# A change to a kernel

A Trainium2 kernel in raw Bass. Each change is traced through the code before it is run; then its result is given, and at the end why.

## The inputs

The reference program's inputs, by name, type and shape:

~~~text
x: float32 [2, 512, 512]
ctx_2048: float32 [2, 1024, 512]
mask_BxS2_bk0: bool [2, 1024]
mask_BxS2_ff1: float32 [2, 1024]
L0_attn_Wq: float32 [512, 512]
L0_attn_Wk: float32 [512, 512]
L0_attn_Wv: float32 [512, 512]
L0_attn_Wo: float32 [512, 512]
L0_ffn_gate_weight: float32 [16, 512]
L0_ffn_e_score_correction_bias: float32 [16]
L0_ffn_gate_proj: float32 [16, 352, 512]
L0_ffn_up_proj: float32 [16, 352, 512]
L0_ffn_down_proj: float32 [16, 512, 352]
L0_ffn_shared_gate_w: float32 [704, 512]
L0_ffn_shared_up_w: float32 [704, 512]
L0_ffn_shared_down_w: float32 [512, 704]
L1_attn_w_in: float32 [3072, 512]
L1_attn_w_out: float32 [512, 2048]
L1_attn_rms_w: float32 [512]
L1_xattn_Wq: float32 [512, 512]
L1_xattn_bq: float32 [512]
L1_xattn_Wk: float32 [512, 512]
L1_xattn_bk: float32 [512]
L1_xattn_Wv: float32 [512, 512]
L1_xattn_bv: float32 [512]
L1_xattn_Wqf: float32 [64, 32]
L1_xattn_Wkf: float32 [64, 32]
L1_xattn_Wo: float32 [512, 512]
L1_xattn_bo: float32 [512]
L1_ffn_w_shared1: float32 [512, 352]
L1_ffn_w_shared2: float32 [352, 512]
L1_ffn_w1: float32 [8, 512, 352]
L1_ffn_w2: float32 [8, 352, 512]
L1_ffn_w_router: float32 [512, 8]
~~~

## The kernel

This version passes the check below. Parts that the changes do not touch are left out, as marked.

~~~python
from contextlib import ExitStack
import concourse.bass as bass
from concourse import mybir
F32 = mybir.dt.float32
F32R = mybir.dt.float32r
BF16 = mybir.dt.bfloat16
I32 = mybir.dt.int32
U8 = mybir.dt.uint8
ALU = mybir.AluOpType
ACT = mybir.ActivationFunctionType
AX = mybir.AxisListType
P = 128
B, T, D = 2, 512, 512
NTOK = B * T
NT = NTOK // P
TT = T // P
KD = D // P
SC = 1024
CT = SC // P
# ... lines 20 to 25 left out
class Signal:
    def __init__(self, sem):
        self.sem, self.value, self.by, self.planned, self.raised = sem, {}, {}, 0, {}
    def plan(self, key, by=1):
        assert key not in self.value, key
        self.planned += by
        self.value[key], self.by[key] = self.planned, by
    def after(self, *key):
        return self.sem, self.value[key]
    def up(self, *key):
        step = 16 if self.by[key] >= 16 else 1
        self.raised[key] = self.raised.get(key, 0) + step
        assert self.raised[key] <= self.by[key], key
        return self.sem, step
class Chain:
    def __init__(self, sem):
        self.sem, self.n = sem, 0
    def up(self):
        self.n += 1
        return self.sem, 1
    def now(self):
        return self.sem, self.n
class Kernel:
    def __init__(self, nc, t, ctx):
        self.nc, self.t, self.ctx = nc, t, ctx
        self.pe, self.act, self.dve, self.pool, self.sp = nc.tensor, nc.scalar, nc.vector, nc.gpsimd, nc.sync
        self.signals = {}
        self.d = Chain(ctx.enter_context(nc.semaphore("dve_chain")))
        self.g = Chain(ctx.enter_context(nc.semaphore("pool_chain")))
        self.bank = [ctx.enter_context(nc.psum_tensor(f"bank{i}", [P, 512], F32)) for i in range(8)]
    def event(self, name, stage=""):
# ... lines 57 to 62 left out
        self.ones, self.earlier = self.sb("ones", [P], BF16), self.sb("earlier", [P], BF16)
# ... lines 64 to 102 left out
    def sb(self, name, shape, dt=F32, scope=None):
        return (scope or self.ctx).enter_context(self.nc.sbuf_tensor(name, [P] + list(shape), dt))
# ... lines 105 to 111 left out
def low_part(dve, lo, src, hi, scale=None, bias=None):
    hi = hi.bitcast(F32)
    if bias is not None:
        return dve.scalar_tensor_tensor(out=lo, in0=src, scalar=bias, in1=hi, op0=ALU.add, op1=ALU.subtract)
    if scale is not None:
        return dve.scalar_tensor_tensor(out=lo, in0=src, scalar=scale, in1=hi, op0=ALU.mult, op1=ALU.subtract)
    return dve.tensor_tensor(lo, src, hi, ALU.subtract)
class Norm:
    def __init__(self, k, name, sb, y=None, rms=None, banks=None):
        self.k, self.name, self.rms, self.banks = k, name, rms, banks or [i % 4 for i in range(NT)]
        n, self.roots = NT, 1 if rms is None else 2
        self.stats, self.moments, self.var = k.stats, sb("moments", [n]), sb("var", [self.roots * n])
        self.inverse, self.u = sb("inv", [self.roots * n]), sb("u", [self.roots * n])
        self.inv = self.inverse[:, (self.roots - 1) * n:]
        self.y = [sb(f"y{i}", [D])[:, :] for i in range(4)] if y is None else y
        self.slots = min(n, len(self.y))
        self.s_y, self.s_t, self.s_hi, self.s_lo = (k.event(f"n_{x}") for x in ("y", "t", "hi", "lo"))
        self.s_shift, self.s_x, self.s_w = k.event("shift", "n"), k.event("moved", "n"), k.event("rms", "n")
        for i in range(n):
            for s in (self.s_y, self.s_t, self.s_hi, self.s_lo):
                s.plan((name, i))
        if rms is not None:
            self.w, self.ln, self.shift = sb("w", [KD]), sb("ln", [n]), sb("shift", [n])
            self.s_shift.plan((name,))
            self.s_x.plan((name,))
            self.s_w.plan((name,), 16)
# ... lines 138 to 285 left out
class Attention:
# ... lines 287 to 293 left out
    def __init__(self, k, name, w_qkv, w_out, heads, qtiles, hd, rotary=None, rms=None):
# ... lines 295 to 298 left out
        sb = lambda nm, shape, dt=F32: k.sb(f"{name}_{nm}", shape, dt, s)
        self.kt, self.vt, self.wt = qtiles, qtiles + 1, qtiles + 2
        self.WH, self.WL = sb("WH", [2 * qtiles + 2, KD, P], F32R), sb("WL", [2 * qtiles + 2, KD, P], F32R)
        self.raw = sb("raw", [2, KD, P])
# ... lines 303 to 312 left out
        self.top, self.total, self.inv = (sb(x, [self.SLOTS, 4]) for x in ("top", "total", "inv"))
# ... lines 314 to 320 left out
        self.queries = [qtiles - 1] + list(range(qtiles - 1))
# ... lines 322 to 370 left out
    def plan(self):
        k, N = self.k, self.name
        sig = lambda x: k.event(x, "a")
# ... lines 374 to 377 left out
        self.s_proj, self.s_vt, self.s_s, self.s_tp, self.s_av, self.s_out = map(sig, (
            "proj", "vt", "s", "tp", "av", "out"))
        self.s_whi, self.s_hi, self.s_vev, self.s_vhi, self.s_ex, self.s_phi, self.s_ohi, self.s_rhi = map(
            sig, ("whi", "hi", "vev", "vhi", "ex", "phi", "ohi", "rhi"))
# ... lines 382 to 401 left out
        freed, ring, self.staged = [[], []], 0, {}
# ... lines 403 to 462 left out
        up, dn = slice(0, hd), slice(hd, P)
# ... lines 464 to 471 left out
        e, N = self.k.sp, self.name
# ... lines 473 to 518 left out
        e, N = self.k.pool, self.name
# ... lines 520 to 557 left out
        e, N = self.k.pool, self.name
# ... lines 559 to 562 left out
        e, N = self.k.act, self.name
# ... lines 564 to 603 left out
        e, N = self.k.act, self.name
# ... lines 605 to 613 left out
        e, N = self.k.act, self.name
# ... lines 615 to 620 left out
        e, N = self.k.act, self.name
# ... lines 622 to 649 left out
        e, N, X = self.k.dve, self.name, self.k.X
# ... lines 651 to 701 left out
        e, N, s = self.k.dve, self.name, self.slot[x]
# ... lines 703 to 709 left out
        e, N, X = self.k.dve, self.name, self.k.X
# ... lines 711 to 739 left out
        e, N = self.k.pe, self.name
# ... lines 741 to 759 left out
        e, N, Q = self.k.pe, self.name, self.qtiles
# ... lines 761 to 799 left out
        e, N = self.k.pe, self.name
# ... lines 801 to 823 left out
        e, N, sl = self.k.pe, self.name, m % self.SLOTS
# ... lines 825 to 839 left out
        e, N = self.k.pe, self.name
# ... lines 841 to 861 left out
class Memory:
    HALF = CT // 2
    def __init__(self, k, ctxT, ctx_rows, mask):
        self.k, self.ctxT, self.rows, self.mask = k, ctxT, ctx_rows, mask
        self.scale = float(D) ** -0.5
        self.scope = s = ExitStack()
        sb = lambda nm, shape, dt=F32: k.sb(f"m_{nm}", shape, dt, s)
        self.craw, self.rraw = k.craw, sb("rraw", [CT, D])
        self.CH, self.CL = sb("CH", [KD, SC], F32R), sb("CL", [KD, SC], F32R)
        self.RH, self.RL = sb("RH", [CT, D], F32R), sb("RL", [CT, D], F32R)
        self.ma, self.mf = sb("ma", [B, SC], U8), sb("mf", [SC])
        self.mb, self.valid, self.ones = sb("mb", [B, SC], BF16), sb("valid", [B]), sb("ones", [P], BF16)
        self.E = [sb(f"E{i}", [SC]) for i in range(2)]
        self.PH, self.PL = [sb(f"PH{i}", [SC], F32R) for i in range(2)], [sb(f"PL{i}", [SC], F32R) for i in range(2)]
        self.top, self.total = sb("top", [NT, 2]), sb("total", [NT, 2])
        self.nb, self.inv = sb("nb", [NT]), sb("inv", [NT])
        self.norm = Norm(k, "m", lambda nm, shape: sb(f"n_{nm}", shape), banks=list(range(NT)))
        sig = lambda x: k.event(x, "m")
        self.s_mask, self.s_c0, self.s_c1, self.s_r = map(sig, ("mask", "c0", "c1", "r"))
        self.s_ones, self.s_mf, self.s_mb, self.s_clo_pool, self.s_rlo_pool = map(
            sig, ("ones", "mf", "mb", "clo_pool", "rlo_pool"))
        self.s_valid, self.s_clo_dve, self.s_rlo_dve = map(sig, ("valid", "clo_dve", "rlo"))
        self.s_chi, self.s_rhi, self.s_phi, self.s_ex = map(sig, ("chi", "rhi", "phi", "ex"))
        self.s_s, self.s_tp, self.s_out = map(sig, ("s", "tp", "out"))
        self.s_nb, self.s_plo, self.s_x = map(sig, ("nb", "plo", "x"))
        self.s_mask.plan((), 32)
        self.s_ones.plan(())
        for b in range(B):
            if b:
                self.s_c0.plan((b,), 16)
                self.s_c1.plan((b,), 16)
            self.s_r.plan((b,), 16)
            for s_ in (self.s_mf, self.s_mb, self.s_valid):
                s_.plan((b,))
            for kk in range(KD):
                self.s_chi.plan((b, kk))
                (self.s_clo_dve if self.on_dve(b, kk) else self.s_clo_pool).plan((b, kk))
            for c in range(CT):
                self.s_rhi.plan((b, c))
                (self.s_rlo_dve if c % 2 else self.s_rlo_pool).plan((b, c))
        for i in range(NT):
            for h in range(2):
                for s_ in (self.s_s, self.s_tp, self.s_phi, self.s_plo):
                    s_.plan((i, h))
                self.s_ex.plan((i, h))
            for s_ in (self.s_out, self.s_nb, self.s_x):
                s_.plan((i,))
    def on_dve(self, b, kk):
        return b == 1 and kk % 2 == 0
    def sp(self, entry):
# ... lines 912 to 916 left out
        for b in range(B):
            if b:
                e.wait_ge(*self.s_clo_pool.after(0, KD - 1))
                e.dma_start(self.craw[:, 0:2, :], self.ctxT[b, :, 0:2, :]).then_inc(*self.s_c0.up(b))
                e.dma_start(self.craw[:, 2:4, :], self.ctxT[b, :, 2:4, :]).then_inc(*self.s_c1.up(b))
            if b:
                e.wait_ge(*self.s_rlo_pool.after(0, CT - 2))
                e.wait_ge(*self.s_rlo_dve.after(0, CT - 1))
            e.dma_start(self.rraw[:, :, :], self.rows[b]).then_inc(*self.s_r.up(b))
# ... lines 926 to 947 left out
    def _context_low(self, e, b, which, event):
        for kk in which:
            e.wait_ge(*self.s_chi.after(b, kk))
            low_part(e, self.CL[:, kk, :], self.craw[:, kk, :], self.CH[:, kk, :]).then_inc(*event.up(b, kk))
    def _rows_low(self, e, b, which, event):
        for c in which:
            e.wait_ge(*self.s_rhi.after(b, c))
            low_part(e, self.RL[:, c, :], self.rraw[:, c, :], self.RH[:, c, :]).then_inc(*event.up(b, c))
    def act(self, entry):
# ... lines 957 to 964 left out
        for n in range(NT + 2):
            if n == TT:
                self._context_high(1)
            if 1 <= n <= NT:
                i = n - 1
                for h in range(2):
# ... lines 971 to 973 left out
                    e.activation(self.PH[i % 2][:, h * 512:h * 512 + 512], self.k.bank[4 + h][:, :], ACT.Copy).then_inc(
# ... lines 975 to 977 left out
            if n < NT:
# ... lines 979 to 981 left out
                for h in range(2):
                    e.activation(self.E[n % 2][:, h * 512:h * 512 + 512], self.k.bank[(2 * n + h) % 4][:, :], ACT.Exp,
                                 bias=self.nb[:, n:n + 1], scale=self.scale,
                                 accum_out=self.total[:, n, h:h + 1]).then_inc(*self.s_ex.up(n, h))
    def _context_high(self, b):
        e = self.k.act
        if b:
            e.wait_ge(*self.s_s.after(b * TT - 1, 1))
        for kk in range(KD):
# ... lines 991 to 994 left out
            e.activation(self.CH[:, kk, :], self.craw[:, kk, :], ACT.Copy).then_inc(*self.s_chi.up(b, kk))
    def _rows_high(self, b):
# ... lines 997 to 1000 left out
        for c in range(CT):
            e.activation(self.RH[:, c, :], self.rraw[:, c, :], ACT.Copy).then_inc(*self.s_rhi.up(b, c))
# ... lines 1003 to 1033 left out
    def _dve_top(self, n):
        e, d, nb = self.k.dve, self.k.d, self.nb[:, n:n + 1]
        for h in range(2):
            e.wait_ge(*self.s_s.after(n, h))
            e.tensor_reduce(self.top[:, n, h:h + 1], self.k.bank[(2 * n + h) % 4][:, :], AX.X, ALU.max).then_inc(*d.up())
        e.wait_ge(*d.now())
        e.tensor_reduce(nb, self.top[:, n, :], AX.X, ALU.max, negate=True).then_inc(*d.up())
        e.wait_ge(*d.now())
        e.tensor_scalar(nb, nb, self.scale, None, ALU.mult).then_inc(*self.s_nb.up(n))
    def _dve_weights(self, i):
        e, d, inv = self.k.dve, self.k.d, self.inv[:, i:i + 1]
        for h in range(2):
            a = slice(h * 512, h * 512 + 512)
            e.wait_ge(*self.s_phi.after(i, h))
            low_part(e, self.PL[i % 2][:, a], self.k.bank[4 + h][:, :], self.PH[i % 2][:, a]).then_inc(*self.s_plo.up(i, h))
# ... lines 1049 to 1088 left out
    def _pe_out(self, i, emptied):
        e, b, bk = self.k.pe, i // TT, 6 + i % 2
        if i % TT == 0:
            e.wait_ge(*self.s_rlo_pool.after(b, CT - 2))
            e.wait_ge(*self.s_rlo_dve.after(b, CT - 1))
# ... lines 1094 to 1096 left out
        product(e, self.k.bank[bk][:, :], [(self.PH[i % 2][:, c * P:(c + 1) * P], self.PL[i % 2][:, c * P:(c + 1) * P])
                                           for c in range(CT)],
                [(self.RH[:, c, :], self.RL[:, c, :]) for c in range(CT)]).then_inc(*self.s_out.up(i))
# ... lines 1100 to 1111 left out
    def _pe_scores(self, i, emptied):
        e, b, ts = self.k.pe, i // TT, slice(i * P, i * P + P)
        if i % TT == 0:
            e.wait_ge(*self.s_clo_pool.after(b, KD - 1))
            if b == 1:
                e.wait_ge(*self.s_clo_dve.after(b, 2))
        for h in range(2):
# ... lines 1119 to 1122 left out
                    [(self.CH[:, kk, a], self.CL[:, kk, a]) for kk in range(KD)], last=False)
            if i % TT == 0 and h == 0:
                e.wait_ge(*self.s_mb.after(b))
# ... lines 1126 to 1138 stand in the diff
        sb = lambda nm, shape, dt=F32: k.sb(f"{name}_{nm}", shape, dt, s)
        self.sb = sb
# ... lines 1141 to 1147 stand in the diff
        spare = [raw[:, a:a + D] for a in range(0, KD * cols - D + 1, D)] + [self.draw[:, c, :] for c in range(3)]
        self.back = [self.rows, spare + [sb(f"back{i}", [D])[:, :] for i in range(len(spare), NT)]]
        xb, ob = sb("xb", [self.XB * D]), sb("ob", [self.OB * D])
        self.xb, self.ob = ([x[:, i * D:(i + 1) * D] for i in range(n)] for x, n in ((xb, self.XB), (ob, self.OB)))
        self.scratch, self.taken = {"early": xb, "late": ob}, {"early": 0, "late": 0}
        self.XH, self.XL = sb("XH", [KD, P], F32R), sb("XL", [KD, P], F32R)
        self.gate = sb("gate", [INNER])
        self.HH, self.HL = sb("HH", [3, P], F32R), sb("HL", [3, P], F32R)
        self.rw, self.RH, self.RL = sb("rw", [KD, R]), sb("rh", [KD, R], F32R), sb("rl", [KD, R], F32R)
        self.bs, self.sc, self.den = sb("bs", [R]), sb("sc", [NT, R]), sb("den", [NT])
        self.chosen = sb("chosen", [NT + 1, R], BF16)
        self.idx = sb("idx", [top, NT], mybir.dt.uint32)
        self.wj = sb("wj", [top, NT])
        self.owner, self.ends = sb("owner", [64], mybir.dt.int32), sb("ends", [R + 2], mybir.dt.int32)
        self.norm = Norm(k, name, lambda nm, shape: sb(f"n_{nm}", shape), self.rows)
        self.steps = [("shared", 0, i) for i in range(NT)] + [("routed", None, i) for i in range(self.NR)] + [
            ("shared", x, i) for x in range(1, shared) for i in range(NT)]
        self.first, self.last = NT, NT + self.NR - 1
        self.groups = 4 if bias is not None else 1
        self.experts = [0] + [shared + g * (R // self.groups) + x for x in range(R // self.groups)
                              for g in range(self.groups)] + list(range(1, shared))
        self.plan()
# ... lines 1170 to 1173 left out
        at = self.taken[where]
# ... lines 1175 to 1188 left out
    def in_turn(self, a):
        return a.rearrange("p t (g s) -> p t s g", g=self.groups)
    def turns(self, a):
        return a.rearrange("p t (s g) -> p t s g", g=self.groups)
    def plan(self):
        k, N = self.k, self.name
        sig = lambda x: k.event(x, "f")
        self.s_router, self.s_bias = sig("router"), sig("bias")
# ... lines 1197 to 1203 stand in the diff
        self.s_got = [[sig(f"got{x}_{i}") for i in range(NT)] for x in range(2)]
        self.s_passed = sig("passed")
        self.s_rlo, self.s_shifted, self.s_chosen, self.s_place, self.s_idx, self.s_owner, self.s_ends = map(
            sig, ("rlo", "shifted", "chosen", "place", "idx", "owner", "ends"))
        self.s_xlo, self.s_hid, self.s_htlo, self.s_ev, self.s_x = map(sig, ("xlo", "hid", "htlo", "ev", "x"))
        self.s_across, self.s_turned = sig("across"), sig("turned")
        self.s_logits, self.s_pos, self.s_xt, self.s_g, self.s_u, self.s_ht, self.s_out = map(
            sig, ("logits", "pos", "xt", "g", "u", "ht", "out"))
        self.s_router.plan((N,), 16)
        if self.bias is not None:
# ... lines 1214 to 1216 left out
        for s_ in (self.s_rhi, self.s_rlo, self.s_logits, self.s_prob, self.s_chosen, self.s_pos, self.s_place,
                   self.s_owner, self.s_ends):
            s_.plan((N,))
# ... lines 1220 to 1232 stand in the diff
        for w in range(self.UB + 1, W + 1):
            self.s_passed.plan((N, w))
            if w == (W - 1 if self.shared > 1 else min(self.R - self.top + 4, W)):
                self.s_passed.plan((N, "early", 0))
            if w == (W - 1 if self.shared > 1 else W):
                self.s_passed.plan((N, "early", 1))
        for j in range(self.top):
# ... lines 1240 to 1258 left out
        self.ahead = 2 if self.shared > 1 else 0
        first = min(2, self.top)
        self.order = [(j, i) for j in range(first) for i in range(NT)] + [
            (j, i) for b in range(B) for j in range(first, self.top) for i in range(b * TT, b * TT + TT)]
        self.adds = [x for x in self.order if x[0] >= self.ahead]
        for j, i in self.adds:
# ... lines 1265 to 1273 stand in the diff
        e.dma_start(self.rw[:, :, :], self.router.rearrange("(k p) n -> p k n", p=P)).then_inc(*self.s_router.up(N))
        if self.bias is not None:
            e.dma_start(self.bs[:, :], self.bias.rearrange("(a n) -> a n", a=1).broadcast_to([P, self.R])).then_inc(
                *self.s_bias.up(N))
        for n in range(self.first - 2, self.last + 3):
            i = n + 2 - self.first
            if i < self.NR:
                if i < self.top:
# ... lines 1282 to 1291 left out
    def sp_landed(self):
        e, N = self.k.sp, self.name
        e.wait_ge(*self.s_ev.after(N, self.last))
        for t in range(self.OB):
            i = self.NR - self.OB + t
            e.wait_ge(*self.s_kept[i % self.OB].after(N, i))
# ... lines 1298 to 1312 stand in the diff
        m.then_inc(*self.s_dlo.up(N, 0))
        self._load_down(1)
        for w in (1, 2):
            self._up(w)
            self._down(w)
        for j in range(self.top):
# ... lines 1319 to 1321 left out
            for i in range(NT):
                e.indirect_dma_start(out=self.k.table[0:self.NR * P, :],
                                     out_offset=bass.IndirectOffsetOnAxis(ap=self.idx[:, j, i:i + 1], axis=0),
                                     in_=self.rows[i], in_offset=None).then_inc(*self.s_sent[j].up(N))
# ... lines 1326 to 1358 left out
    def _gather_early(self, j):
        e, N, W = self.k.pool, self.name, len(self.experts)
        if j:
            e.wait_ge(*self.s_ulo.after(N, W - 1))
            e.wait_ge(*self.s_dlo.after(N, W - 1))
        reg = self.k.pool_registers[4]
        self._load_bounded(e, self.k.pool_loaded[0:1], [reg], self.ends[0:1, self.R + j:self.R + j + 1])
        e.wait_ge(self.s_ev.sem, reg)
        e.sem_inc(*self.s_passed.up(N, "early", j))
# ... lines 1368 to 1371 left out
        for reg, x in zip(to, loaded):
# ... lines 1373 to 1382 left out
    def _gather(self, j, i):
        self.k.pool.indirect_dma_start(
            out=self.back[j % 2][i], out_offset=None, in_=self.k.table[0:self.NR * P, :],
            in_offset=bass.IndirectOffsetOnAxis(ap=self.idx[:, j, i:i + 1], axis=0)).then_inc(
# ... lines 1387 to 1389 left out
    def _load_up(self, w):
        e, N = self.k.pool, self.name
        if w:
            e.wait_ge(*self.s_ulo.after(N, w - 1))
        e.dma_start(self.uraw[:, :, :], self.w_up[self.experts[w]]).then_inc(*self.s_up.up(N, w))
# ... lines 1395 to 1397 left out
    def _load_down(self, w):
        e, N, x = self.k.pool, self.name, self.experts[w]
        if w:
            e.wait_ge(*self.s_dlo.after(N, w - 1))
        e.dma_start(self.draw[:, 0:2, :], self.w_down[x, 0:256, :].rearrange("(k p) n -> p k n", p=P)).then_inc(
            *self.s_down.up(N, w))
        e.dma_start(self.draw[0:96, 2, :], self.w_down[x, 256:INNER, :]).then_inc(*self.s_down.up(N, w))
    def _up(self, w):
        e, N, b = self.k.pool, self.name, self.buffer(w)
        e.wait_ge(*self.s_up.after(N, w))
        e.tensor_copy(self.UH[:, b, :, :], self.uraw[:, :, :]).then_inc(*self.s_uhi.up(N, w))
        e.wait_ge(*self.s_uhi.after(N, w))
        low_part(e, self.UL[:, b, :, :], self.uraw[:, :, :], self.UH[:, b, :, :]).then_inc(*self.s_ulo.up(N, w))
        if w + 1 < len(self.experts):
            self._load_up(w + 1)
    def _down(self, w):
        e, N, b = self.k.pool, self.name, self.down_buffer(w)
# ... lines 1415 to 1417 left out
        m.then_inc(*self.s_dhi.up(N, w))
        e.wait_ge(*self.s_dhi.after(N, w))
        for half in self.halves():
            m = self._down_low(w, half)
        m.then_inc(*self.s_dlo.up(N, w))
        if w + 1 < len(self.experts):
            self._load_down(w + 1)
    def act(self, entry):
        e, N, bank = self.k.act, self.name, self.k.bank
        e.wait_ge(*entry)
        e.wait_ge(*self.s_router.after(N))
        e.activation(self.RH[:, :, :], self.rw[:, :, :], ACT.Copy).then_inc(*self.s_rhi.up(N))
        self.norm.act(then=self._act_first)
        self._act_logits(1)
        if self.bias is not None:
            e.wait_ge(*self.s_logits.after(N))
            e.activation(self.sc[:, :, :], self._logits(), ACT.Sigmoid).then_inc(*self.s_prob.up(N))
        else:
            e.wait_ge(*self.s_shifted.after(N))
            e.activation(self.sc[:, :, :], self.sc[:, :, :], ACT.Exp).then_inc(*self.s_prob.up(N))
# ... lines 1438 to 1452 left out
    def _act_logits(self, b):
        e, N = self.k.act, self.name
        e.wait_ge(*self.s_across.after(N, b))
        e.activation(self.ob[b][0:self.R, :], self.k.bank[4 + b][0:self.R, :], ACT.Copy).then_inc(*self.s_turned.up(N, b))
    def _act_rows(self, i):
        e, N = self.k.act, self.name
        e.wait_ge(*self.s_xt.after(N, i))
        if i >= 1:
            e.wait_ge(*(self.s_u if self.gated else self.s_g).after(N, self.first + i - 1))
# ... lines 1462 to 1471 stand in the diff
            e.wait_ge(*self.s_down.after(N, 0))
            ps, ks = self.halves()[i - KD]
            e.activation(self.DH[ps, db, ks, :], self.draw[ps, ks, :], ACT.Copy).then_inc(*self.s_dhi_act.up(N, i - KD))
# ... lines 1475 to 1479 left out
    def dve(self, entry):
        e, N, X, bank = self.k.dve, self.name, self.k.X, self.k.bank
        e.wait_ge(*entry)
        e.wait_ge(*self.s_rhi.after(N))
        low_part(e, self.RL[:, :, :], self.rw[:, :, :], self.RH[:, :, :]).then_inc(*self.s_rlo.up(N))
        e.memset(self.chosen[:, NT, :], 0.0).then_inc(*self.k.d.up())
        self.norm.dve()
# ... lines 1487 to 1494 stand in the diff
                self._dve_rows(0)
            if n < len(self.steps) and self.gated:
                e.wait_ge(*self.s_gate.after(N, n))
# ... lines 1498 to 1521 left out
    def _some(self, steps, n):
        for _ in range(n):
            next(steps, None)
    def _dve_rows(self, i):
        e, N = self.k.dve, self.name
# ... lines 1527 to 1530 left out
        e, N, X = self.k.dve, self.name, self.k.X
# ... lines 1532 to 1543 left out
        e, N, X = self.k.dve, self.name, self.k.X
# ... lines 1545 to 1552 left out
    def _ranks(self, v, same, before, ge, top):
# ... lines 1554 to 1569 left out
        e.tensor_scalar(before, before, 0.5 - top, None, ALU.is_ge).then_inc(*d.up())
# ... lines 1571 to 1576 left out
    def _largest(self, v, above):
        e, d, R, top = self.k.dve, self.k.d, self.R, self.top
        best, nth, both = self.banked(0, 384, [NT, 8]), self.banked(7, 256, [NT, R]), self.banked(7, 384, [NT, R])
        of, equal = self.scratched("of", "early", [NT]), self.scratched("equal", "early", [NT, R])
        each = lambda a: a.rearrange("p (t a) -> p t a", a=1).broadcast_to([P, NT, R])
        e.wait_ge(*d.now())
        for i in range(NT):
            e.max(out=best[:, i, :], in_=v[:, i, :]).then_inc(*d.up())
            yield
        least = best[:, :, top - 1:top].broadcast_to([P, NT, R])
        e.wait_ge(*d.now())
        e.tensor_tensor(above, v, least, ALU.is_gt).then_inc(*d.up())
        yield
        e.tensor_tensor(equal, v, least, ALU.is_equal).then_inc(*d.up())
        yield
        e.wait_ge(*d.now())
        e.tensor_reduce(of, above, AX.X, ALU.add).then_inc(*d.up())
        yield
        self._sums(nth, equal)
        yield
        e.wait_ge(*d.now())
        e.tensor_tensor(nth, nth, each(of), ALU.add).then_inc(*d.up())
        yield
        e.wait_ge(*d.now())
# ... lines 1601 to 1609 stand in the diff
        late = lambda name, shape: self.scratched(name, "late", shape)
        den, sc, lg = self.den[:, :], self.sc[:, :, :], self._logits()
        each = lambda a: a.rearrange("p (t a) -> p t a", a=1).broadcast_to([P, NT, R])
        self.go, chosen = self.banked(7, P, [NT, R]), early("chosen", [NT, R])
        e.wait_ge(*self.s_logits.after(N))
        e.memset(self.go, 1.0).then_inc(*d.up())
        yield
        e.wait_ge(*d.now())
        e.memset(self.go[:, :, 0:1], 0.0).then_inc(*d.up())
        yield
        kept = self.taken["early"]
        if self.bias is not None:
            G, TOPG, factor = self.groups, 2, 2.5
            S_ = R // G
            bs, cb, gb = self.banked(0, 144, [R]), self.banked(0, 160, [NT, R]), self.banked(0, 288, [NT, G])
            ch, pair, gs = early("ch", [NT, R]), early("pair", [NT * G, 6]), early("gs", [NT, G])
            gt, before = early("gt", [NT * G, S_]), self.banked(0, 320, [NT, G])
            ge = [early(f"ge{i}", [NT, G]) for i in range(2)]
            e.wait_ge(*self.s_bias.after(N))
            e.tensor_copy(bs, self.bs[:, :]).then_inc(*d.up())
            yield
            e.wait_ge(*self.s_prob.after(N))
            e.wait_ge(*d.now())
            for to in (cb, ch):
                e.tensor_tensor(to, sc, bs.rearrange("p (a r) -> p a r", a=1).broadcast_to([P, NT, R]),
                                ALU.add).then_inc(*d.up())
                yield
            flat = lambda a: a.rearrange("p t (g s) -> p (t g) s", g=G)
# ... lines 1638 to 1647 left out
            group = yield from self._ranks(gs, gb, before, ge, TOPG)
            gf = group.rearrange("p t g -> p (t g)")
            e.wait_ge(*d.now())
# ... lines 1651 to 1657 stand in the diff
            e.wait_ge(*self.s_logits.after(N))
            e.tensor_reduce(mx, lg, AX.X, ALU.max).then_inc(*d.up())
            yield
            e.wait_ge(*d.now())
            e.tensor_tensor(sc, lg, each(mx), ALU.subtract).then_inc(*self.s_shifted.up(N))
            yield
            e.wait_ge(*self.s_prob.after(N))
            rest = self.banked(0, 144, [NT])
            e.tensor_reduce(rest, sc, AX.X, ALU.add).then_inc(*d.up())
            yield
            e.wait_ge(*d.now())
            e.reciprocal(rest, rest).then_inc(*d.up())
            yield
# ... lines 1671 to 1683 stand in the diff
        self._sums(nth, mine)
        yield
        order = late("order", [NT, R])
        e.wait_ge(*d.now())
        e.tensor_tensor(order, nth, mine, ALU.mult).then_inc(*d.up())
        yield
        more, tiles, below = early("more", [R, 7]), self.banked(0, 480, [R]), early("below", [R, R])
        end, before, place = late("end", [R]), early("before", [R]), late("place", [NT, R])
# ... lines 1692 to 1733 left out
        e.tensor_tensor(self.turns(share), self.in_turn(sc), self.turns(mine), ALU.mult).then_inc(*d.up())
# ... lines 1735 to 1761 left out
    def _tables(self, end, ones, count):
        e, d, N, R, NR = self.k.dve, self.k.d, self.name, self.R, self.NR
        past = ones[:, :, :].rearrange("p n r -> p (n r)").bitcast(BF16).rearrange("p (n r) -> p n r", r=R)
        e.tensor_scalar(self.ends[0:1, 0:R], end[0:1, :], float(self.s_out.value[N, NT - 1]), None, ALU.add).then_inc(
# ... lines 1766 to 1785 left out
    def pe(self, entry):
        e, N, bank = self.k.pe, self.name, self.k.bank
# ... lines 1788 to 1792 left out
        emptied.update({4 + b: self.s_turned.after(N, b) for b in range(B)})
        emptied[7] = self.s_place.after(N)
        at = {}
        for n in range(len(self.steps) + 1):
            if n == self.first:
                self._pe_down(n - 1, at, emptied)
# ... lines 1799 to 1805 stand in the diff
            if n >= 1 and n != self.first:
                self._pe_down(n - 1, at, emptied)
            if n < len(self.steps):
                e.wait_ge(*(self.s_hid if self.gated else self.s_gate).after(N, n))
                e.wait_ge(*emptied[1])
                for c, (r0, rows) in enumerate(ITILES):
                    m = e.transpose(bank[1][0:rows, c * P:(c + 1) * P], self.gate[:, r0:r0 + rows], self.k.ident[:, :])
# ... lines 1813 to 1815 left out
        e, N = self.k.pe, self.name
# ... lines 1817 to 1824 left out
        e, N, R = self.k.pe, self.name, self.R
# ... lines 1826 to 1833 left out
    def _pe_turn_logits(self, b):
        e, N, R = self.k.pe, self.name, self.R
# ... lines 1836 to 1839 left out
        if b == B - 1:
            m.then_inc(*self.s_logits.up(N))
    def _pe_places(self, emptied):
        e, N, R = self.k.pe, self.name, self.R
# ... lines 1844 to 1846 left out
        e.wait_ge(*self.s_chosen.after(N))
# ... lines 1848 to 1851 left out
        e.matmul(out, self.k.ones[:, :], self.chosen[:, NT:, :].broadcast_to([P, NT + 1, R]), start=False, stop=True).then_inc(*self.s_pos.up(N))
        emptied[0] = self.s_place.after(N)
    def _weights_at(self, n, at):
        e, N = self.k.pe, self.name
        kind, x, i = self.steps[n]
        if kind == "shared":
            w = 0 if x == 0 else len(self.experts) - 1
            if i == 0:
                e.wait_ge(*self.s_ulo.after(N, w))
# ... lines 1861 to 1865 left out
        if i % 8 == 0:
            m = min(8, self.NR - i)
            self._load_bounded(e, self.k.pe_loaded[0:m], self.k.pe_registers[i // 8 % 2][0:m], self.owner[0:1, i:i + m])
# ... lines 1869 to 1875 stand in the diff
        self._weights_at(n, at)
        buf = at[n][1]
        if kind == "shared":
# ... lines 1879 to 1891 left out
    def _pe_down(self, n, at, emptied):
        e, N, bk = self.k.pe, self.name, self.out_bank(n)
        kind, x, i = self.steps[n]
        reg, _, buf = at[n]
        if reg is None:
            if i == 0:
                e.wait_ge(*self.s_dlo.after(N, 0 if x == 0 else len(self.experts) - 1))
        else:
            e.wait_ge(self.s_dlo.sem, reg)
# ... lines 1901 to 1904 left out
        product(e, self.k.bank[bk][:, :], [(self.HH[0:rows, c, :], self.HL[0:rows, c, :])
                                           for c, (_, rows) in enumerate(ITILES)],
                [(flat(self.DH[0:rows, buf, c, :]), flat(self.DL[0:rows, buf, c, :]))
                 for c, (_, rows) in enumerate(ITILES)]).then_inc(*self.s_out.up(N, n))
# ... lines 1909 to 1914 left out
class Linear:
    HN, HD, FD = 16, 32, 64
    G, VA, NP = P // 32, 33, 8
    PAIRS = {5: (0, 1, 2), 6: (3, 4, 5), 7: (6, 7)}
    def __init__(self, k, t, free):
        self.k, self.t, self.free = k, t, free
        HN, HD, FD, VA, NP = self.HN, self.HD, self.FD, self.VA, self.NP
        self.scope = s = ExitStack()
        sb = lambda nm, shape, dt=F32: k.sb(f"lin_{nm}", shape, dt, s)
# ... lines 1924 to 1930 left out
        self.raw = sb("raw", [KD, D])
# ... lines 1932 to 1952 left out
        sig = lambda x: k.event(x, "l")
        self.s_w, self.s_small, self.s_fr, self.s_ctx, self.s_am, self.s_bo = map(
            sig, ("w", "small", "fr", "ctx", "am", "bo"))
        self.s_frz, self.s_zero, self.s_flo, self.s_wlo_pool, self.s_clo_pool = map(
            sig, ("frz", "zero", "flo", "wlo", "clo_pool"))
# ... lines 1958 to 1960 left out
        self.s_wlo_dve, self.s_clo_dve, self.s_klo, self.s_v, self.s_kf, self.s_vlo, self.s_kflo = map(
            sig, ("wlo_dve", "clo_dve", "lo", "v", "kf", "vlo", "kflo"))
# ... lines 1963 to 1965 left out
        self.s_q, self.s_qf, self.s_read, self.s_ot, self.s_out = map(sig, ("g", "u", "s", "ot", "out"))
# ... lines 1967 to 2017 left out
    def weights(self, x, kk, a):
# ... lines 2019 to 2030 left out
    def sp(self, entry):
# ... lines 2032 to 2046 left out
        for b in range(B):
            for h in range(2):
# ... lines 2049 to 2052 left out
                if h == 0:
                    if b:
                        e.wait_ge(*self.s_kf.after(b - 1, CT - 1, 1))
# ... lines 2056 to 2068 left out
    def pool(self, entry):
# ... lines 2070 to 2079 left out
        for x in "kq":
            e.wait_ge(*self.s_fhi.after(x))
            low_part(e, self.F[x][1][:, :], self.FR[x][:, :], self.F[x][0][:, :]).then_inc(*self.s_flo.up(x))
# ... lines 2083 to 2092 left out
    def _weights_low(self, e, x, event):
        for kk in range(KD):
            if self.on_pool(x, kk) == (event is self.s_wlo_pool):
                e.wait_ge(*self.s_whi.after(x, kk))
                hi, lo = self.weights(x, kk, slice(0, D))
                low_part(e, lo, self.raws(x)[:, kk, :], hi).then_inc(*event.up(x, kk))
    def _context_low(self, e, b, h, which, event):
        hs = slice(h * 512, h * 512 + 512)
        for kk in which:
            e.wait_ge(*self.s_chi.after(b, h, kk))
            low_part(e, self.CL[:, kk, hs], self.craw[kk], self.CH[:, kk, hs]).then_inc(*event.up(b, h, kk))
    def act(self, entry):
        e, bank = self.k.act, self.k.bank
# ... lines 2106 to 2110 left out
        for b in range(B):
            if b:
                self._context_high(b, 0, range(KD))
            for i in range(CT):
# ... lines 2115 to 2119 left out
                if i % 4 == 0:
                    for c in range(KD):
                        e.wait_ge(*self.s_k.after(b, i // 4, c))
                        e.activation(self.KH[:, c, :], bank[c][:, :], ACT.Identity, bias=self.bk[:, c:c + 1]).then_inc(
# ... lines 2124 to 2170 left out
        for kk in which:
# ... lines 2172 to 2182 left out
        for kk in which:
            e.activation(self.CH[:, kk, h * 512:h * 512 + 512], self.craw[kk], ACT.Copy).then_inc(
                *self.s_chi.up(b, h, kk))
    def dve(self, entry):
        e, d, bank, X = self.k.dve, self.k.d, self.k.bank, self.k.X
        HD, VA = self.HD, self.VA
# ... lines 2189 to 2194 left out
        for b in range(B):
# ... lines 2196 to 2198 left out
            for i in range(CT):
# ... lines 2200 to 2207 left out
                if i % 4 == 0:
                    for c in range(KD):
                        e.wait_ge(*self.s_khi.after(b, i // 4, c))
                        low_part(e, self.KL[:, c, :], bank[c][:, :], self.KH[:, c, :], bias=self.bk[:, c:c + 1]).then_inc(
# ... lines 2212 to 2224 left out
        for b in range(B):
            for c in range(KD + 1):
                if c < KD:
                    e.wait_ge(*self.s_qhi.after(b, c))
                    low_part(e, self.KL[:, c, :], bank[c % 2][:, :], self.KH[:, c, :], bias=self.bq[:, c:c + 1]).then_inc(
# ... lines 2230 to 2253 left out
    def _sums_low(self):
        e, FD, VA = self.k.dve, self.FD, self.VA
        for h in range(2):
            ps, es = slice(h * FD, (h + 1) * FD), slice(h * VA, (h + 1) * VA)
            e.wait_ge(*self.s_kvhi.after(h))
            low_part(e, self.kvL[ps, :, es], self.acc[ps, :, es], self.kvH[ps, :, es]).then_inc(*self.s_kvlo.up(h))
    def _values_and_features(self, b, i):
        e, bank = self.k.dve, self.k.bank
        before = (b, i - 1) if i else (b - 1, CT - 1)
# ... lines 2263 to 2274 left out
        low_part(e, self.vHL[i % 2][:, 1, :, :], self.v[:, :, :], self.vHL[i % 2][:, 0, :, :]).then_inc(
            *self.s_vlo.up(b, i))
        for c in range(2):
            fs = slice(c * 512, c * 512 + 512)
            e.wait_ge(*self.s_kfhi.after(b, i, c))
            low_part(e, self.kfL[i % 2][:, fs], self.kf[:, fs], self.kfH[i % 2][:, fs]).then_inc(
# ... lines 2281 to 2297 left out
        e, bank = self.k.pe, self.k.bank
# ... lines 2299 to 2329 left out
    def _pe_keys(self, b, h, emptied):
# ... lines 2331 to 2335 left out
        for c in range(KD):
            if c in emptied:
                e.wait_ge(*emptied[c])
            for kk in range(KD):
                if b == 0 and h == 0 and c == 0:
                    e.wait_ge(*self.s_clo_dve.after(0, 0, kk))
# ... lines 2342 to 2345 left out
    def _pe_values_and_features(self, b, i, emptied):
        e, bank = self.k.pe, self.k.bank
# ... lines 2348 to 2352 left out
        product(e, bank[4][:, :], [(self.CH[:, kk, a], self.CL[:, kk, a]) for kk in range(KD)],
                [self.weights("v", kk, slice(0, D)) for kk in range(KD)]).then_inc(*self.s_vp.up(b, i))
# ... lines 2355 to 2368 left out
    def _pe_contract(self, b, i, emptied):
        e, bank, VA = self.k.pe, self.k.bank, self.VA
        e.wait_ge(*self.s_vlo.after(b, i))
        e.wait_ge(*self.s_kflo.after(b, i, 1))
        for r, ps in self.PAIRS.items():
# ... lines 2374 to 2378 left out
            for d, p in enumerate(ps):
                fs, at = slice(p * P, p * P + P), d * 4 * VA
                both = self.vHL[i % 2][:, :, 2 * p:2 * p + 2, :].rearrange("p x h e -> p x (h e)")
# ... lines 2382 to 2390 left out
    def _pe_query(self, b, c, emptied):
        e, r = self.k.pe, c % 2
        e.wait_ge(*emptied[r])
        product(e, self.k.bank[r][:, :], [self.weights("q", kk, slice(c * P, c * P + P)) for kk in range(KD)],
                [(self.k.YH[:, kk, b * T:b * T + T], self.k.YL[:, kk, b * T:b * T + T])
                 for kk in range(KD)]).then_inc(*self.s_q.up(b, c))
# ... lines 2397 to 2430 left out
    def _pe_project(self, b, i, emptied):
# ... lines 2432 to 2434 left out
            e.wait_ge(*self.s_wlo_pool.after("o", KD - 1))
        e.wait_ge(*self.s_olo.after(b, i))
        e.wait_ge(*emptied[r])
# ... lines 2438 to 2443 stand in the diff
def program(nc, t):
    with ExitStack() as ctx:
        k = Kernel(nc, t, ctx)
# ... lines 2447 to 2457 left out
        rows = lambda x: x.rearrange("b (t p) d -> p (b t) d", p=P)
        for i, s in enumerate(s_in):
            k.sp.dma_start(k.X[:, 2 * i:2 * i + 2, :], rows(t["x"])[:, 2 * i:2 * i + 2, :]).then_inc(*s.up())
# ... lines 2461 to 2470 left out
        k.context_ahead(t["ctxT"])
        entry = None
        stages = (
# ... lines 2474 to 2485 stand in the diff
            stage.pool(entry)
            stage.act(entry)
            if entry is None:
                stage.dve(entry, loaded)
            else:
                stage.dve(entry)
            stage.pe(entry)
# ... lines 2493 to 2496 left out
        for i in range(NT):
            k.sp.wait_ge(*stage.done(i))
            k.sp.dma_start(rows(t["out"])[:, i:i + 1, :], k.X[:, i:i + 1, :]).then_inc(*s_end.up())
# ... lines 2500 to 2516 left out
    q, kk, v, o = (i[f"L0_attn_W{x}"].T for x in "qkvo")
# ... lines 2518 to 2521 left out
    kk, v = w[:, 2048:2560], w[:, 2560:]
# ... lines 2523 to 2532 left out
    up = np.stack(two(i["L0_ffn_shared_up_w"]) + list(i["L0_ffn_up_proj"]))
# ... lines 2534 to 2564 left out
~~~

## The check

Each version is built for the chip and then run in the instruction-level simulator with its race detector on. The run must end, and the outputs must be finite and agree with the reference within bounds. A version can fail by a data race, a semaphore race, a deadlock, NaN or inf, wrong values, a read of memory that it has not written, or a refusal by the build. The simulator fills memory that was never written with NaN and refuses most reads of bytes that still belong to an earlier tile. The race detector takes semaphore waits and drains, with what follows from them, as order. Queue order serves between TensorE's matmuls and transposes, except in the row-tile case below; on another engine it does not order a compute instruction's write after an earlier compute instruction's read, whatever the distance. It also counts as data races, when nothing orders them, two engines on one PSUM bank and 32-partition quadrant, reads included; two matmuls from different row tiles of one tiling mode into one bank and quadrant; and two Pool instructions in which different Q7 cores both read or both write the same 16 partitions, the cores being counted from each operand's start partition. A wait on an engine's compute instruction covers its earlier compute instructions. Most reads of SBUF or PSUM bytes last written under another tensor's name are refused, padding included.

## Change 1, to the kernel above

~~~diff
--- before.py
+++ after.py
@@ -1126,13 +1126,17 @@
             e.matmul(self.k.bank[bk][:, :], self.ones[:, :], self.mb[:, b, a], start=False, stop=True).then_inc(
                 *self.s_s.up(i, h))
             emptied[bk] = self.s_ex.after(i, h)
+    def freed(self):
+        raw = [self.s_clo_pool.after(B - 1, KD - 1), self.s_clo_dve.after(B - 1, KD - 2)]
+        rows = [self.s_rlo_pool.after(B - 1, CT - 2), self.s_rlo_dve.after(B - 1, CT - 1)]
+        return {"raw": raw, "draw": rows, "weights": [self.s_s.after(NT - 1, 1)]}
     def end(self):
         self.scope.close()
         return self.s_x.after(NT - 1)
 class Mixture:
     XB, OB, UB, DB = 3, 2, 3, 3
-    def __init__(self, k, name, w_up, w_down, routed, shared, gated, router, bias, top):
-        self.k, self.name, self.w_up, self.w_down = k, name, w_up, w_down
+    def __init__(self, k, name, w_up, w_down, routed, shared, gated, router, bias, top, freed, turn, apart=0):
+        self.k, self.name, self.w_up, self.w_down, self.freed, self.turn = k, name, w_up, w_down, freed, turn
         self.R, self.shared, self.gated, self.router, self.bias, self.top = routed, shared, gated, router, bias, top
         self.NR = (top * NTOK + routed * (P - 1)) // P
         self.scope = s = ExitStack()
@@ -1141,7 +1145,10 @@
         R, cols = routed, INNER * (2 if gated else 1)
         self.cols = cols
         self.uraw, self.draw = sb("uraw", [KD, cols]), sb("draw", [3, D])
-        self.UH, self.UL = sb("UH", [self.UB, KD, cols], F32R), sb("UL", [self.UB, KD, cols], F32R)
+        self.UH = sb("UH", [self.UB, KD, cols], F32R)
+        if apart:
+            sb("apart", [apart])
+        self.UL = sb("UL", [self.UB, KD, cols], F32R)
         self.DH, self.DL = sb("DH", [self.DB, 3, D], F32R), sb("DL", [self.DB, 3, D], F32R)
         self.rows = [sb(f"row{i}", [D])[:, :] for i in range(NT)]
         raw = self.uraw[:, :, :].rearrange("p k n -> p (k n)")
@@ -1197,7 +1204,7 @@
         self.s_up, self.s_down = sig("up"), sig("down")
         self.s_xin = [sig(f"x_in{i}") for i in range(self.XB)]
         self.s_kept = [sig(f"kept{i}") for i in range(self.OB)]
-        self.s_uhi_act, self.s_dhi_act, self.s_rhi, self.s_prob = map(sig, ("uhi_act", "dhi_act", "rhi", "prob"))
+        self.s_dhi_act, self.s_rhi, self.s_prob = map(sig, ("dhi_act", "rhi", "prob"))
         self.s_xhi, self.s_gate, self.s_hthi = map(sig, ("xhi", "gate", "hthi"))
         self.s_uhi, self.s_ulo, self.s_dhi, self.s_dlo = map(sig, ("uhi", "ulo", "dhi", "dlo"))
         self.s_sent = [sig(f"sent{j}") for j in range(6)]
@@ -1220,13 +1227,11 @@
         for b in range(B):
             self.s_across.plan((N, b))
             self.s_turned.plan((N, b))
-        for kk in range(KD):
-            self.s_uhi_act.plan((N, kk))
         for i in range(2):
             self.s_dhi_act.plan((N, i))
         for w in range(len(self.experts)):
             self.s_up.plan((N, w), 16)
-            for s_ in (self.s_ulo, self.s_dlo) + ((self.s_uhi, self.s_dhi) if w else ()):
+            for s_ in (self.s_ulo, self.s_dlo, self.s_uhi) + ((self.s_dhi,) if w else ()):
                 s_.plan((N, w))
             self.s_down.plan((N, w), 32)
         W = len(self.experts)
@@ -1265,9 +1270,9 @@
             self.s_x.plan((N, j, i))
         self.added = {}
     def buffer(self, w):
-        return (self.s_ulo.value[self.name, w]) % self.UB
+        return (self.s_ulo.value[self.name, w] + self.turn) % self.UB
     def down_buffer(self, w):
-        return (self.s_dlo.value[self.name, w]) % self.DB
+        return (self.s_dlo.value[self.name, w] + self.turn) % self.DB
     def sp(self, entry):
         e, N = self.k.sp, self.name
         e.wait_ge(*entry)
@@ -1298,15 +1303,17 @@
             e.sem_inc(*self.s_ev.up(N, "landed", t))
     def pool(self, entry):
         e, N, W = self.k.pool, self.name, len(self.experts)
+        for x in self.freed["raw"]:
+            e.wait_ge(*x)
+        self._load_up(0)
+        for x in self.freed["draw"]:
+            e.wait_ge(*x)
+        self._load_down(0)
+        for x in self.freed["weights"]:
+            e.wait_ge(*x)
+        self._up(0)
         e.wait_ge(*entry)
-        self._load_up(0)
-        self._load_down(0)
         e.wait_ge(*self.norm.s_y.after(N, NT - 1))
-        for kk in range(KD):
-            e.wait_ge(*self.s_uhi_act.after(N, kk))
-            m = low_part(e, self.UL[:, self.buffer(0), kk, :], self.uraw[:, kk, :], self.UH[:, self.buffer(0), kk, :])
-        m.then_inc(*self.s_ulo.up(N, 0))
-        self._load_up(1)
         for i, half in enumerate(self.halves()):
             e.wait_ge(*self.s_dhi_act.after(N, i))
             m = self._down_low(0, half)
@@ -1462,10 +1469,7 @@
         e.activation(self.XH[:, :, :], self.k.bank[0][:, :].rearrange("p (c t) -> p c t", c=KD), ACT.Copy).then_inc(
             *self.s_xhi.up(N, i))
     def _act_first(self, i):
-        e, N, b, db = self.k.act, self.name, self.buffer(0), self.down_buffer(0)
-        if i < KD:
-            e.wait_ge(*self.s_up.after(N, 0))
-            e.activation(self.UH[:, b, i, :], self.uraw[:, i, :], ACT.Copy).then_inc(*self.s_uhi_act.up(N, i))
+        e, N, db = self.k.act, self.name, self.down_buffer(0)
         if i == TT:
             self._act_logits(0)
         if KD <= i < KD + 2:
@@ -1487,8 +1491,7 @@
         routing = self._route()
         adds, done = self.adds, 0
         self.x_last = {}
-        if self.bias is None:
-            self._some(routing, 4)
+        self._some(routing, 4 if self.bias is None else 10)
         for n in range(len(self.steps) + 1):
             if n == self.first:
                 self._evict(n - 1)
@@ -1601,9 +1604,7 @@
         e.scalar_tensor_tensor(out=both, in0=nth, scalar=float(top), in1=equal, op0=ALU.is_le,
                                op1=ALU.mult).then_inc(*d.up())
         yield
-        e.wait_ge(*d.now())
-        e.tensor_tensor(above, above, both, ALU.add).then_inc(*d.up())
-        yield
+        return both
     def _route(self):
         e, d, N, R = self.k.dve, self.k.d, self.name, self.R
         early = lambda name, shape: self.scratched(name, "early", shape)
@@ -1651,7 +1652,7 @@
             e.tensor_tensor(gt, c4, gf.rearrange("p (n a) -> p n a", a=1).broadcast_to([P, NT * G, S_]),
                             ALU.mult).then_inc(*d.up())
             yield
-            yield from self._largest(gt.rearrange("p (t g) s -> p t (g s)", g=G), chosen)
+            level = yield from self._largest(gt.rearrange("p (t g) s -> p t (g s)", g=G), chosen)
         else:
             factor = 1.0
             mx = early("mx", [NT])
@@ -1671,13 +1672,14 @@
             e.wait_ge(*d.now())
             e.tensor_tensor(sc, sc, each(rest), ALU.mult).then_inc(*d.up())
             yield
-            yield from self._largest(sc, chosen)
-        C, self.taken["early"] = chosen, kept
+            level = yield from self._largest(sc, chosen)
+        self.taken["early"] = kept
         mine, share = late("mine", [NT, R]), late("share", [NT, R])
         e.wait_ge(*d.now())
-        e.tensor_copy(self.turns(self.chosen[:, 0:NT, :]), self.in_turn(C)).then_inc(*self.s_chosen.up(N))
-        yield
-        e.tensor_copy(self.turns(mine), self.in_turn(C)).then_inc(*d.up())
+        e.tensor_tensor(self.turns(self.chosen[:, 0:NT, :]), self.in_turn(chosen), self.in_turn(level),
+                        ALU.add).then_inc(*self.s_chosen.up(N))
+        yield
+        e.tensor_tensor(self.turns(mine), self.in_turn(chosen), self.in_turn(level), ALU.add).then_inc(*d.up())
         yield
         e.wait_ge(*d.now())
         nth = self.banked(7, 256, [NT, R])
@@ -1799,7 +1801,7 @@
                 self._pe_rows(0, emptied)
             if n < len(self.steps):
                 self._pe_up(n, at, emptied)
-            if n == 3:
+            if n == 2:
                 self._pe_places(emptied)
             if self.first <= n < self.last:
                 self._pe_rows(n + 1 - self.first, emptied)
@@ -1869,7 +1871,7 @@
         reg = self.k.pe_registers[i // 8 % 2][i % 8]
         v = e.snap(reg, min_val=1, max_val=64)
         e.wait_ge(self.s_ulo.sem, reg)
-        at[n] = (reg, bass.ds(v % self.UB, 1), bass.ds(v % self.DB, 1))
+        at[n] = (reg, bass.ds((v + self.turn) % self.UB, 1), bass.ds((v + self.turn) % self.DB, 1))
     def _pe_up(self, n, at, emptied):
         e, N, bank = self.k.pe, self.name, self.k.bank
         kind, x, i = self.steps[n]
@@ -2438,6 +2440,9 @@
         product(e, self.k.bank[r][:, :], [(self.oH[i % 2][:, c, :], self.oL[i % 2][:, c, :]) for c in range(KD)],
                 [self.weights("o", c, slice(0, D)) for c in range(KD)]).then_inc(*self.s_out.up(b, i))
         emptied[r] = self.s_x.after(b, i)
+    def freed(self):
+        queries = [self.s_q.after(B - 1, KD - 1)]
+        return {"raw": queries, "draw": [], "weights": []}
     def end(self):
         self.scope.close()
         return self.s_x.after(B - 1, TT - 1)
@@ -2474,12 +2479,12 @@
                 lambda: Attention(k, "a0", t["a0_qkv"], t["a0_wo"], heads=4, qtiles=1, hd=32),
                 lambda: Memory(k, t["ctxT"], t["ctx"], t["mem_mask"]),
                 lambda: Mixture(k, "f0", t["f0_up"], t["f0_down"], routed=16, shared=2, gated=True,
-                                router=t["f0_router"], bias=t["f0_bias"], top=6),
+                                router=t["f0_router"], bias=t["f0_bias"], top=6, freed=stage.freed(), turn=2),
                 lambda: Attention(k, "a1", t["a1_qkv"], t["a1_wo"], heads=2, qtiles=4, hd=64, rotary=t["rotary"],
                                   rms=t["rms_w"]),
                 lambda: Linear(k, t, stage.projections_done()),
                 lambda: Mixture(k, "f1", t["f1_up"], t["f1_down"], routed=8, shared=1, gated=False,
-                                router=t["f1_router"], bias=None, top=2))
+                                router=t["f1_router"], bias=None, top=2, freed=stage.freed(), turn=1, apart=256))
         for make in stages:
             stage = make()
             stage.sp(entry)
~~~

### Trace

1. Hunks in order.
 - `Memory.freed` lists waits on clo, rlo and s. `Mixture` takes `freed`, `turn` and `apart`.
 - An `apart` pad goes between UH and UL.
 - `uhi_act` is dropped, and `s_uhi` is planned for w=0.
 - `turn` is added in `buffer` and `down_buffer`.
 - Pool loads uraw and draw and runs `_up(0)` before `entry`.
 - ACT no longer writes UH.
 - DVE runs 10 routing steps before the loop in f0 (earlier 0); f1 keeps its 4.
 - `_largest` returns `both`, and the add moves into the writes of `self.chosen` and `mine`.
 - `_pe_places` moves from n==3 to n==2.
 - The dynamic buffer index adds `turn`.
 - `Linear.freed` lists s_q. The stage list passes turn=2 for f0, and turn=1 with apart=256 for f1.

2. Which `stage` does `stage.freed()` see? The lambda runs inside `stage = make()`, so the name still holds the previous object: Memory for f0, Linear for f1. The keys exist: on_dve(1,kk) holds for kk 0 and 2, so clo_pool has (1,3) and clo_dve has (1,2). rlo_pool ends at c=6 and rlo_dve at c=7. No missing key.

3. f0 sizes per partition, with INNER 352 and cols 704. uraw is 4·704·4 = 11264 bytes, at 0 to 11264 of the stage region. draw follows to 17408. UH has 33792 bytes, so buffer 0 is 17408 to 28672. UL starts at 51200, with buffer 0 at 51200 to 62464. `s_ulo.value` for w=0 is 1 in the first Mixture, so buffer(0) = (1+2)%3 = 0.

4. What lies under these bytes in Memory? rraw, CH, CL, RH and RL are 16384 bytes each, and so is craw. The allocation of craw is left out. If craw heads the region, the map is craw 0–16384, rraw –32768, CH –49152, CL –65536. Then uraw is in craw, draw in craw and rraw, UH buffer 0 in rraw, and UL buffer 0 in CL. These are the arrays that "raw", "draw" and "weights" name. If craw lay elsewhere, uraw would be on rraw with only clo awaited; the printed lines do not show that.

5. Are the last readers covered under that map? craw is read by `_context_high(1)` and by the low parts; each low part waits for chi, so clo(1,3) and clo(1,2) cover both. rraw is read by ACT and then by the low parts, which wait for rhi, so rlo covers it. CL is read by PE in `_pe_scores`; s_s(7,1) is raised by the last matmul of the last tile. RH, RL, PH and PL lie above 65536 and are not touched early. Closed under that map.

6. Early order on Pool: `_load_up(0)` has no inner wait for w=0. `_up(0)` waits for s_up(0), copies to UH, waits for its own s_uhi, writes UL, raises ulo, then calls `_load_up(1)`. That call waits for ulo(0) before overwriting uraw. s_uhi is planned for every w now, so `up` has its key. The explicit `_load_up(1)` is gone and load 1 is issued once. The loop `for w in (1, 2)` still follows. draw is read by ACT after s_down(0), and DH is written only after ACT's entry.

7. Semaphores: can an early increment meet an old wait? Event names appear to be shared across stages ("g", "u", "s" in Linear). The early increments touch up, down, uhi and ulo. Memory's printed names include none of them, nor do Linear's printed names; lines 1958-1960 are left out. In f1 the ulo values start at 19, after f0's 18 experts, and Linear's s_q(1,3) comes long after f0's waits. Nothing found.

8. Ring rotation: ulo and dlo values for w are equal, and the static and dynamic forms both give (v+turn)%3. For f1 w=0 that is (19+1)%3 = 2; for w=3 it is (22+1)%3 = 2, three experts later as before. A constant shift keeps every reuse distance.

9. f1 sizes, cols 352: uraw 0–5632, draw –11776, UH –28672 with buffer 2 at 23040–28672, pad 1024 to 29696, UL buffer 2 at 40960–46592. The start at 40960 is a multiple of 8192, which is the size of one [KD, D] F32 array divided evenly. Linear's remaining allocations (1924-1930, 1932-1952) are left out, so it cannot be settled whether query-only arrays lie there. s_q(1,3) ends all reads by the query products. A raw read by Pool for the "o" low part is not ordered by s_q on printed lines. This stays the open risk.

10. DVE's first steps (10 in f0, 4 in f1): do they block? In f1 they are two memsets, max and shift. They need s_logits. ACT raises prob after logits with no dependence on the step loop. f0's opening needs s_bias, logits and prob, likewise independent. PSUM bank 0 scratch begins only after s_logits, hence after the norm tiles have been consumed. Closes.

11. The moved add: `self.chosen` = in_turn(chosen) + in_turn(level). One input is in SBUF, the other in bank 7 columns 384–512; the Trainium skill's PSUM page permits one PSUM tensor input for VectorE. The output is bf16 in SBUF with values 0 or 1. The AP ranks match the existing `share` instruction. `e.wait_ge(*d.now())` precedes it and covers `both` and `above`. `mine` reads the same operands, and the next wait covers it. nth uses columns 256–384, disjoint from level. PE holds off bank 7 until s_place. `kept` is taken after `chosen` is allocated, so early scratch does not reuse its bytes.

12. Can `_pe_places` at n==2 deadlock? PE waits for s_chosen before `_pe_down(1)`, so DVE must reach chosen before it evicts tile 1. For f1 the chosen write was step 23 with 4 taken ahead, 19 left in the loop; now it is step 22 with 4 ahead, 18 left. If 19 fitted in 3 trips at 7 or more each, 2 trips give 14; if in 4 trips at 5 each, 3 trips give 15. Neither bound alone covers 18; the per-trip count is left out. For f0 the demand falls by 11 steps for one trip lost; the per-trip count and `_ranks` are left out. About 40 steps over four trips is 10 a trip, which the 11 cover; over three it would be tight. No cycle follows from the printed lines.

13. Weighing: the riskiest new accesses are Pool's early writes over the previous stage. In f0 the closing line is `for x in self.freed["weights"]: e.wait_ge(*x)` with the waits above it, and the byte map fits those lists exactly. The f1 overlay and the step counts of f0 and f1 are unproven, with no fault shown. A pass is expected; a data race in f1 is the chief alternative, and a stall at `_pe_places` comes second.

Verdict before the run: it passes the check (chance of passing: 70 in 100).

### Result

The version failed with a data race.

~~~text
PsumBankConflict: PSUM bank conflict (core 0): Activation READ(bank7) and the earlier DVE WRITE(bank7) both use PSUM bank 7, partitions 0-31, and nothing orders them: the earlier instruction is DVE instruction #703 and engine Activation is only synchronized with DVE instructions through #702.
Prior Instruction I-6667 : DVE Memset wait:S[f_logits]>=1 out=[dt.float32@bank7_set+128:[[512, 128], [1, 128]]] mode=Const constant=1065353216  update:S[dve_chain]++1
Current Instruction I-5860 : ACT Activation wait:S[f_logits]>=1 out=[dt.float32@f0_sc_set:[[128, 128], [1, 128]]] in=[dt.float32@bank7_set:[[512, 128], [1, 128]], 0, 1, 0] func=ActivationFunctionType.Sigmoid  update:S[f_prob]++1
~~~

## Trying a fix

In f0, ACT's Sigmoid I-5860 reads `self._logits()` in bank 7. DVE's Memset I-6667, `e.memset(self.go, 1.0)`, writes columns 128 to 255 there. Both wait only for `f_logits` >= 1. ACT is synchronized with DVE through #702, and the memset is #703. Disjoint columns do not help, since the conflict is by bank and quadrant. The change from 0 to 10 ahead in `_some` put the memset before the loop's `s_gate` wait, which likely ordered it behind the Sigmoid. Step 10 checked for blocking only. The memset has to wait for `s_prob`, raised by the Sigmoid. That also covers the next memset and the `bs` copy to bank 0. Only the bias branch may wait so: in f1, `s_prob` needs `s_shifted`, raised later by DVE, and its Exp reads SBUF.

~~~diff
--- before.py
+++ after.py
@@ -1614,4 +1614,6 @@
         self.go, chosen = self.banked(7, P, [NT, R]), early("chosen", [NT, R])
         e.wait_ge(*self.s_logits.after(N))
+        if self.bias is not None:
+            e.wait_ge(*self.s_prob.after(N))
         e.memset(self.go, 1.0).then_inc(*d.up())
         yield
~~~

In f0 the first DVE write to bank 7 now follows the Sigmoid's read, and the ten steps ahead stay. ACT reaches `s_prob` through the norm, the turned logits and `s_logits`, with no need of routing steps, so no cycle appears. No count or allocation changes. What remains is what the first fault may have hidden: the `_pe_places` move in f0, PSUM use in left-out lines, and Pool's early writes over Linear's arrays in f1. A pass is more likely than not. Chance of passing: 76 in 100.

The patched version passed the check.

The pass confirms the cause: with the memset behind `s_prob`, no other fault shows. The patch cures the fault and keeps the ten steps ahead, and the branch's later `s_prob` wait is now redundant. "Step 10 checked for blocking only" is too strong, since that step also placed bank 0 scratch after `s_logits`. The `s_gate` wait is printed, but where the loop advances the routing and where ACT raises `s_gate` are left out, so that ordering is inferred. A simulator pass settles nothing about the chip.

## Why change 1 failed

The deciding rule is bank × quadrant exclusion, stated in the check and repeated by the message. The Trainium skill's PSUM page measures ScalarE with VectorE accesses at disjoint columns raising `PSUM_COLLISION`, so an overlap in time on the chip would do harm. Neither version was run there.

In the passing kernel f0 took no early steps. What protected the Sigmoid was likely the loop's `e.wait_ge(*self.s_gate.after(N, n))`, because a wait on an engine's compute instruction covers its earlier compute instructions.

The trace in hindsight. Step 10 went wrong. Its question was "do they block?", and it closed f0 with "likewise independent". It treated ACT's prob instruction as something that arrives, not as a reader of PSUM. It also looked at bank 0 and left out bank 7, although the first two yielded steps write `self.banked(7, P, [NT, R])`. Step 11 weighed bank 7 only against PE, through `s_place`.

The printed code showed the risk. The offset P in `banked(7, P, ...)` leaves 128 columns in front, exactly NT·R = 8·16 for f0, and the Sigmoid reads `self._logits()` on the same wait as the memset. The body of `_logits` is left out; the message confirms that the read starts at column 0 of bank 7. Asking which waits the moved steps left behind would have found it.

The step counts of step 12 for f1 (23 to 22, 19 to 18 left) hold. The `_pe_places` move weighed there and the f1 overlay doubted in step 9 are unchanged in the patched version, which passed, so the check found no fault in either. Step 13 named a data race as chief alternative, but at the wrong place.

To carry over. When instructions are moved ahead of a loop, list the waits they used to follow and check each PSUM bank they touch against every engine released by the same semaphore, even where the columns are disjoint.
